# A change to a kernel

A Trainium2 kernel in raw Bass. Each change is traced through the code before it is run; then its result is given, and at the end why.

## The kernel

This version passes the check below. Parts that the changes do not touch are left out, as marked.

~~~python
import concourse.bass as bass
from concourse import mybir
from contextlib import ExitStack
FP32 = mybir.dt.float32
BF16 = mybir.dt.bfloat16
I32 = mybir.dt.int32
ALU = mybir.AluOpType
ACT = mybir.ActivationFunctionType
AX = mybir.AxisListType.X
class Chain:
    def __init__(self, engine, sem):
        self.engine, self.sem, self.base, self.k, self.closed = engine, sem, 0, 0, True
    def turn(self, i, per):
        if self.closed:
            self.start, self.closed = self.base, False
        self.at, self.k, self.per = i * per + self.start, 0, per
        return self
    def straight(self):
        self.start = self.at = self.base
        self.k, self.per, self.closed = 0, None, False
        return self
    def link(self, instruction):
        self.k += 1
        instruction.then_inc(self.sem, 1)
        self.engine.wait_ge(self.sem, self.at + self.k)
    def publish(self, instruction, sem, count):
        instruction.then_inc(sem, 1)
        self.engine.wait_ge(sem, count)
    def done(self, turns):
        assert self.per in (None, self.k), (self.k, self.per)
        self.base, self.closed = self.start + turns * self.k, True
def first_then_rest(engine, turns, body):
    body(0)
    with engine.Fori(1, turns) as i:
        body(i)
def gps_layer_kernel(nc, x, src, dst, gnn_w, gnn_al, gnn_ar, mix_wqkv, mix_mem, mix_wout, mix_bout,
                     mix_gout, mix_gpre, wr, br, ln_g, ln_b, w1, b1, w2, b2, out):
    P = 128
    N, D = x.shape
    E = src.shape[0]
    NT = (N + P - 1) // P
    LAST = N - (NT - 1) * P
    HEADS, HD = gnn_al.shape[1], gnn_al.shape[2]
    HP = HD + 1
    KC = D // P
    EP = 125
    EC = E // EP
# ... lines 48 to 54 stand in the diff
    assert TURNS <= P
    NSLOT = NG * G
    COLBITS = 13
    assert NT * P <= 1 << COLBITS
    PADCOL = NT * P - 1
    PADREC = (P << COLBITS) + PADCOL
    TW = HEADS * HP + 6
    SK = 10
    STURNS = EC // SK
    assert SK * STURNS == EC
    MH, MD, MM = mix_mem.shape[1], mix_mem.shape[2], mix_mem.shape[3]
    HID = MH * MD
    QW = 3 * HID
    NE, FH = w1.shape[0], w1.shape[2]
# ... lines 69 to 74 stand in the diff
    top = ExitStack()
    def sem(name):
        return top.enter_context(nc.semaphore(name))
    def sb(stack, name, shape, dt=FP32):
        return stack.enter_context(nc.sbuf_tensor(name, shape, dt))
    def pb(stack, name, shape, dt=FP32):
        return stack.enter_context(nc.psum_tensor(name, shape, dt))
    with top:
        X = sb(top, "X", [P, NT, D])
        ident = sb(top, "ident", [P, P])
        identb = sb(top, "identb", [P, P], BF16)
        iota_row = sb(top, "iota_row", [P, P])
        iota_i = sb(top, "iota_i", [P, 1], I32)
        iota_p = sb(top, "iota_p", [P, 1])
        ones = sb(top, "ones", [P, P])
        hl = sb(top, "hl", [P, NT, HEADS])
        start_row = sb(top, "start_row", [P, NT])
        block_of = sb(top, "block_of", [1, NG], I32)
        acc = sb(top, "acc", [P, NT, HEADS * HP])
# ... lines 94 to 96 left out
def binning_and_nodes(nc, v):
    P, N, D, E, NT, LAST, HEADS, HD, HP, KC = (v[k] for k in ("P", "N", "D", "E", "NT", "LAST", "HEADS", "HD", "HP", "KC"))
    EP, EC, G, NG, NSLOT, COLBITS, PADREC, SK, STURNS, TW = (v[k] for k in ("EP", "EC", "G", "NG", "NSLOT", "COLBITS", "PADREC", "SK", "STURNS", "TW"))
    MH, MD, MM, HID, QW, BIG, LN_EPS = (v[k] for k in ("MH", "MD", "MM", "HID", "QW", "BIG", "LN_EPS"))
    X, ident, identb, iota_row, iota_i, iota_p, ones, hl, start_row, block_of, acc = (v[k] for k in ("X", "ident", "identb", "iota_row", "iota_i", "iota_p", "ones", "hl", "start_row", "block_of", "acc"))
    sem, sb, pb, slots, table = v["sem"], v["sb"], v["pb"], v["slots"], v["table"]
    x = v["x"]
    LG = G.bit_length() - 1
    PAIR = MM
    with ExitStack() as s:
# ... lines 107 to 113 left out
        bin_f, mask, scan, rank = (edge_list(n) for n in range(3, 7))
        part = edge_list(0)
        counts = sb(s, "counts", [EP, NT])
        before = sb(s, "before", [EP, NT])
# ... lines 118 to 124 left out
        giota = sb(s, "giota", [NT, NG])
        reached = giota
        padrec = sb(s, "padrec", [P, NSLOT // P], I32)
        block_f = sb(s, "block_f", [1, NG])
        sl, sc, sd, spe, sdv, sfill = (sem(n) for n in ("edges_loaded", "constants_made", "list_chain", "counts_summed", "counts_ready", "slots_filled"))
        x_loaded = sem("x_loaded")
        with ExitStack() as s2:
            ps_before = pb(s2, "ps_before", [EP, 512])
            ps_total = pb(s2, "ps_total", [P, 512])
            ps_col = pb(s2, "ps_col", [P, 512])
            ps_block = pb(s2, "ps_block", [P, 512])
# ... lines 136 to 144 left out
            def _(act):
# ... lines 146 to 149 left out
                act.dma_start(X[0:LAST, NT - 1, :], x[(NT - 1) * P:N, :]).then_inc(x_loaded, 16)
                act.wait_ge(x_loaded, 16 * ((NT - 1 + 7) // 8 + 1))
            @block.gpsimd
            def _(pool):
# ... lines 154 to 156 left out
                pool.iota(giota[:], pattern=[[1, NG]], base=0, channel_multiplier=0, allow_small_or_imprecise_dtypes=True).then_inc(sc, 1)
# ... lines 158 to 161 left out
            def _(dve):
                c = Chain(dve, sd)
# ... lines 164 to 166 left out
                c.link(dve.tensor_copy(iota_p[:], iota_i[:]))
                c.link(dve.tensor_scalar(ident[:], iota_row[:], iota_p[:], None, ALU.is_equal))
                c.link(dve.tensor_copy(identb[:], ident[:]))
                c.link(dve.tensor_scalar(tri[:], iota_row[:], iota_p[:], None, ALU.is_gt))
                c.link(dve.tensor_single_scalar(bins_i, rows_i, 7, ALU.logical_shift_right))
                c.link(dve.tensor_copy(bin_f, bins_i))
                c.link(dve.tensor_scalar(bins_i, rows_i, P - 1, COLBITS, ALU.bitwise_and, ALU.logical_shift_left))
# ... lines 174 to 215 left out
            def _(pe):
# ... lines 217 to 223 left out
                pe.matmul(ps_block[0:1, 0:NG], ones[0:NT, 0:1], reached[:], start=True, stop=True).then_inc(spe, 1)
        nodes(nc, {**v, **locals()})
def nodes(nc, v):
    P, N, D, E, NT, LAST, HEADS, HD, HP, KC = (v[k] for k in ("P", "N", "D", "E", "NT", "LAST", "HEADS", "HD", "HP", "KC"))
    EP, EC, G, NG, NSLOT, COLBITS, PADREC, SK, STURNS, TW = (v[k] for k in ("EP", "EC", "G", "NG", "NSLOT", "COLBITS", "PADREC", "SK", "STURNS", "TW"))
    MH, MD, MM, HID, QW, BIG, LN_EPS = (v[k] for k in ("MH", "MD", "MM", "HID", "QW", "BIG", "LN_EPS"))
    X, ident, identb, iota_row, iota_i, iota_p, ones, hl, acc = (v[k] for k in ("X", "ident", "identb", "iota_row", "iota_i", "iota_p", "ones", "hl", "acc"))
    sem, sb, pb, slots, table, records, qkv = (v[k] for k in ("sem", "sb", "pb", "slots", "table", "records", "qkv"))
    GW = HEADS * HD
    with ExitStack() as s:
# ... lines 234 to 296 left out
        S = {n: sem(n) for n in names}
# ... lines 298 to 300 left out
        def _(sp):
            def turn(i, u):
                if not isinstance(i, int) or i > 0:
                    sp.wait_ge(S[f"scattered{u}"], i * 16 * SK)
                j = i * 2 + u
                sp.dma_start(staged[:, u, :, :], records[:, :, bass.ds(j * SK, SK)]).then_inc(S[f"records_staged{u}"], 16)
# ... lines 307 to 314 left out
        def _(pool):
            def turn(i, u):
                pool.wait_ge(S[f"records_staged{u}"], (i + 1) * 16)
                pool.sem_inc(S["records_taken"], 1)
                for k in range(SK):
                    pool.indirect_dma_start(slots, bass.IndirectOffsetOnAxis(staged[:, u, 0, k:k + 1], 0),
                                            staged[:, u, 1, k:k + 1], None).then_inc(S[f"scattered{u}"], 16)
# ... lines 322 to 329 left out
        def _(act):
# ... lines 331 to 353 left out
            def tile(i, u):
                t = i * 2 + u
                later = not isinstance(i, int) or i > 0
# ... lines 357 to 361 left out
                act.activation(xnt[:, u, :, :], ps_t[u][:], ACT.Copy).then_inc(S["xnt_ready"], 1)
# ... lines 363 to 365 left out
                act.activation(h_raw[:, u, :], ps_g[u][:, 0:GW], ACT.Copy).then_inc(S["h_copied"], 1)
                act.activation(qkv[:, bass.ds(t, 1), 0:QW].rearrange("p a c -> p (a c)"), ps_q[u][:, 0:QW], ACT.Copy,
                               scale=rms[:, bass.ds(t, 1)]).then_inc(S["qkv_kept"], 1)
# ... lines 369 to 376 left out
            act.activation(qkv[:, :, 0:HID], qkv[:, :, 0:HID], ACT.Exp).then_inc(S["q_exp"], 1)
            act.wait_ge(S["k_shifted"], 1)
            act.activation(mem_e, mem_k, ACT.Exp, bias=kmax[:, 1:2]).then_inc(S["mem_ready"], 1)
            def ktile_exp(i, u):
# ... lines 381 to 383 left out
                act.activation(ktile[:, u, :], qkv[:, bass.ds(t, 1), HID:2 * HID].rearrange("p a c -> p (a c)"), ACT.Exp).then_inc(S["k_exp"], 1)
# ... lines 385 to 389 left out
            def mix_tile(i, u):
# ... lines 391 to 394 left out
                act.activation(qt[:, u, :], ps_t[u][:, 0, :], ACT.Copy).then_inc(S["q_t_kept"], 1)
                act.wait_ge(S["mixed"], t + 1)
                act.activation(junk, ps_g[u][:, 0:D], ACT.Square, accum_out=n2[:, bass.ds(t, 1)]).then_inc(S["act_chain"], 1)
                act.activation(qkv[:, bass.ds(t, 1), HID:HID + D].rearrange("p a c -> p (a c)"), ps_g[u][:, 0:D], ACT.Copy).then_inc(S["mix_kept"], 1)
# ... lines 399 to 414 left out
        def _(dve):
# ... lines 416 to 442 left out
            for h in range(MH):
                ins = dve.tensor_scalar(blockm[:, h * MD:(h + 1) * MD], p5.to_broadcast([P, MD]), float(h), MD ** -0.5, ALU.is_equal, ALU.mult)
# ... lines 445 to 447 left out
            def tile(i, u):
                t = i * 2 + u
                later = not isinstance(i, int) or i > 0
# ... lines 451 to 464 left out
                for n in range(2):
                    ins = dve.tensor_tensor(prod[:, n * GW:(n + 1) * GW].rearrange("p (h c) -> p h c", h=HEADS), row_tile[:, u, :, 0:HD],
# ... lines 467 to 507 left out
            c.link(dve.tensor_tensor(res3, hr3, parts[:, :, 0:4], ALU.subtract))
            c.link(dve.tensor_copy(parts[:, :, 4:8], res3))
            c.link(dve.tensor_tensor(res3, res3, parts[:, :, 4:8], ALU.subtract))
# ... lines 511 to 520 left out
            def q_tile(i, u):
                t = i * 2 + u
                if not isinstance(i, int) or i > 0:
                    dve.wait_ge(S["q_t"], t - 1)
                sums = qsum[:, bass.ds(t * MH, MH)].unsqueeze(2).broadcast_to([P, MH, MD])
# ... lines 526 to 536 left out
            with dve.Fori(0, NT) as t:
                c.turn(t, 2)
# ... lines 539 to 544 left out
        def _(pe):
            def transposes(t, u):
                pe.wait_ge(S["normed"], t + 1)
                for k in range(KC):
                    ins = pe.transpose(ps_t[u][:, k, :], xn[:, u, k * P:(k + 1) * P], ident[:])
                ins.then_inc(S["transposed"], 1)
            def products(t, u):
# ... lines 552 to 554 left out
                for k in range(KC):
                    ins = pe.matmul(ps_q[u][:, 0:QW], xnt[:, u, k, :], w_all[:, k, GW:GW + QW], start=(k == 0), stop=(k == KC - 1))
                ins.then_inc(S["projected"], 1)
            def tile(i, u):
                t = i * 2 + u
                if not isinstance(i, int) or i > 0:
# ... lines 561 to 578 left out
            def context(i, u):
                t = i * 2 + u
                pe.wait_ge(S["k_exp"], t + 1)
                pe.matmul(ps_c[:, 0:HID + 1], ktile[:, u, :], qkv[:, bass.ds(t, 1), 2 * HID:3 * HID + 1].rearrange("p a c -> p (a c)"),
                          start=False, stop=isinstance(i, int) and t == NT - 1).then_inc(S["k_used"], 1)
# ... lines 584 to 593 left out
            pe.wait_ge(S["wc_kept"], 1)
            def mix_tile(i, u):
                t = i * 2 + u
                if not isinstance(i, int) or i > 0:
                    pe.wait_ge(S["q_t_kept"], t - 1)
                    pe.wait_ge(S["mix_kept"], t - 1)
                pe.wait_ge(S["q_scaled"], t + 1)
                pe.transpose(ps_t[u][:, 0, :], qs[:, u, :], ident[:]).then_inc(S["q_t"], 1)
                pe.wait_ge(S["q_t_kept"], t + 1)
                pe.matmul(ps_g[u][:, 0:D], qt[:, u, :], wc, start=True, stop=False)
                pe.matmul(ps_g[u][:, 0:D], ones[0:1, :], bout[0:1, :], start=False, stop=True).then_inc(S["mixed"], 1)
            def mix_pair(i):
                mix_tile(i, 0)
                mix_tile(i, 1)
# ... lines 608 to 615 stand in the diff
    TILES = UN * GT
    MAIN = TURNS // 16 * 16
    with ExitStack() as s:
        rank_t = sb(s, "rank_t", [TURNS, UN * G], BF16)
        columns = sb(s, "columns", [P, TURNS, TILES], I32)
        rank_e = sb(s, "rank_e", [P, TURNS, TILES])
        maxima = sb(s, "maxima", [P, NT, HEADS])
        pick = sb(s, "pick", [3 * HEADS, HEADS, P], BF16)
        with ExitStack() as s2:
            packed = sb(s2, "packed", [TURNS, UN * G], I32)
            packed_f = sb(s2, "packed_f", [TURNS, UN * G])
            shifted = sb(s2, "shifted", [TURNS, UN * G], I32)
            flat = sb(s2, "flat", [P, TURNS, TILES], I32)
            head_no = sb(s2, "head_no", [3 * HEADS, HEADS, P])
            part_i = sb(s2, "part_i", [P, 1], I32)
            part_f = sb(s2, "part_f", [P, 1])
            ps = [pb(s2, f"ps_slots{i}", [P, 512]) for i in range(UN)]
# ... lines 633 to 635 left out
            def _(sp):
                view = slots.rearrange("(i c) o -> i (c o)", i=TURNS)
                sp.dma_start(packed[0:MAIN, :], view[0:MAIN, :]).then_inc(loaded, 16)
                sp.dma_start(packed[MAIN:TURNS, :], view[MAIN:TURNS, :]).then_inc(loaded, 16)
            @block.gpsimd
            def _(pool):
                pool.iota(head_no[:], pattern=[[1, HEADS], [0, P]], base=0, channel_multiplier=0, allow_small_or_imprecise_dtypes=True).then_inc(made, 1)
                pool.memset(maxima[:], -BIG)
                pool.memset(acc[:], 0.0).then_inc(made, 1)
            @block.vector
            def _(dve):
                c = Chain(dve, chain)
# ... lines 648 to 651 left out
                c.link(dve.tensor_scalar(pick[:], head_no[:], part_f[0:3 * HEADS, :], None, ALU.is_equal))
                dve.wait_ge(loaded, 32)
                dve.tensor_copy(packed_f[:], packed[:]).then_inc(ready, 1)
                c.link(dve.tensor_single_scalar(shifted[:], packed[:], COLBITS, ALU.logical_shift_right))
                c.link(dve.tensor_copy(rank_t[:], shifted[:]))
                for u in range(UN):
                    dve.wait_ge(turned, u + 1)
                    c.link(dve.tensor_copy(flat[:, :, u * GT:(u + 1) * GT].rearrange("p i k -> p k i"),
                                           ps[u][:, 0:GT * TURNS].rearrange("p (k i) -> p k i", k=GT)))
                c.link(dve.tensor_single_scalar(columns[:], flat[:], (1 << COLBITS) - 1, ALU.bitwise_and))
                c.link(dve.tensor_single_scalar(flat[:], flat[:], COLBITS, ALU.logical_shift_right))
                c.link(dve.tensor_copy(rank_e[:], flat[:]))
                c.done(1)
            @block.tensor
            def _(pe):
                pe.wait_ge(ready, 1)
                for u in range(UN):
                    for k in range(GT):
                        ins = pe.transpose(ps[u][:, k * TURNS:(k + 1) * TURNS], packed_f[:, (u * GT + k) * P:(u * GT + k + 1) * P],
                                           ident[0:TURNS, 0:TURNS])
                    ins.then_inc(turned, 1)
# ... lines 673 to 719 stand in the diff
                    wait(pool, f"indices_staged{u}", i * 16 + 16)
                    wait(pool, "summed", (i - 1) * UN + u + 1)
# ... lines 722 to 825 stand in the diff
                c.link(dve.reciprocal(den, den))
                c.link(dve.tensor_tensor(a4[:, :, :, 0:HD], a4[:, :, :, 0:HD], den.unsqueeze(3).broadcast_to([P, NT, HEADS, HD]), ALU.mult))
                x4 = X[:, :, :].rearrange("p t (h c) -> p t h c", h=HEADS)
                c.link(dve.tensor_tensor(x4, x4, a4[:, :, :, 0:HD], ALU.add))
# ... lines 830 to 879 stand in the diff
    sem, sb, pb = v["sem"], v["sb"], v["pb"]
    w1, w2, wr, br, b1, b2, ln_g, ln_b, out = (v[k] for k in ("w1", "w2", "wr", "br", "b1", "b2", "ln_g", "ln_b", "out"))
    SG = 256
    ST = SG // P
    EG = (2 * NT * P + NE * (SG - 1)) // SG
    EG += EG % 2
    in_slots = nc.dram_tensor("in_slots", [EG * SG, D], FP32).ap()
    out_slots = nc.dram_tensor("out_slots", [EG * SG, D], FP32).ap()
    with ExitStack() as s:
        mean1, rstd1, mean2, rstd2 = (sb(s, n, [P, NT]) for n in ("mean1", "rstd1", "mean2", "rstd2"))
        slot_of = sb(s, "slot_of", [P, NT, 2])
        weight = sb(s, "weight", [P, NT, 2])
        expert_of = sb(s, "expert_of", [1, EG], I32)
# ... lines 893 to 895 left out
        with ExitStack() as s2:
# ... lines 897 to 915 left out
            ps_u = [pb(s2, f"ps_u{i}", [P, 512]) for i in range(2)]
            ps_l = [pb(s2, f"ps_l{i}", [P, 512]) for i in range(2)]
            ps_w = pb(s2, "ps_w", [P, 512])
            ps_s = pb(s2, "ps_s", [P, 512])
# ... lines 920 to 925 left out
            def _(sp):
# ... lines 927 to 934 left out
                rows = in_slots.shape[0]
                assert rows % P == 0
                n = 0
                for r in range(0, rows, FILL):
                    m = min(FILL, rows - r)
# ... lines 940 to 949 left out
            def _(act):
# ... lines 951 to 954 left out
                def tile(i, u):
                    t = i * 2 + u
                    act.wait_ge(S["u_turned"], t + 1)
                    if not isinstance(i, int) or i > 0:
                        act.wait_ge(S["logits_done"], t - 1)
                    act.activation(ut[:, u, :, :], ps_u[u][:, 0:D].rearrange("p (k c) -> p k c", k=KC), ACT.Copy).then_inc(S["ut_kept"], 1)
# ... lines 961 to 967 left out
                act.activation(prob[:], prob[:], ACT.Exp).then_inc(S["prob_made"], 1)
            @block.vector
            def _(dve):
                c = Chain(dve, S["f_chain"])
                def moments(mean, rstd, n):
                    c.link(dve.tensor_tensor(mean, stats[:, :, 1], stats[:, :, 4], ALU.add))
                    c.link(dve.tensor_tensor(rstd, stats[:, :, 1], stats[:, :, 4], ALU.subtract))
# ... lines 975 to 989 left out
                def tile(i, u):
                    t = i * 2 + u
                    later = not isinstance(i, int) or i > 0
# ... lines 993 to 1038 left out
                for e in range(NE):
                    ins = dve.tensor_tensor_scan(pos[:, :, e], rest[:, :, e], rest[:, :, e], before[:, e:e + 1], ALU.add, ALU.max)
# ... lines 1041 to 1053 left out
            def _(pe):
# ... lines 1055 to 1058 left out
                def tile(i, u):
# ... lines 1060 to 1063 left out
                    for k in range(KC):
                        ins = pe.transpose(ps_u[u][:, k * P:(k + 1) * P], u_tile[:, u, k * P:(k + 1) * P], ident[:])
                    ins.then_inc(S["u_turned"], 1)
# ... lines 1067 to 1078 left out
        with ExitStack() as s2:
# ... lines 1080 to 1085 left out
            def _(dve):
                def tile(i, u):
# ... lines 1088 to 1091 left out
                    dve.tensor_scalar(u_tile[:, u, :], X[:, tt, :].rearrange("p a c -> p (a c)"), mean1[:, tt], rstd1[:, tt],
                                      ALU.subtract, ALU.mult).then_inc(S["d_normed"], 1)
# ... lines 1094 to 1097 left out
                    dve.tensor_scalar(v_tile[:, u, :], u_tile[:, u, :], mean2[:, tt], rstd2[:, tt], ALU.subtract, ALU.mult).then_inc(S["d_ready"], 1)
# ... lines 1099 to 1117 left out
        with ExitStack() as s2:
# ... lines 1119 to 1130 left out
            def turns(engine, step):
                def turn(i):
                    step(i, 0)
                    step(i, 1)
                turn(0)
                with engine.Fori(1, EG // 2 - 1) as i:
                    turn(i)
                turn(EG // 2 - 1)
            def wait(engine, name, value):
                if not isinstance(value, int) or value > 0:
                    engine.wait_ge(S[name], value)
# ... lines 1142 to 1146 left out
            def _(sp):
                def step(i, u):
                    g = i * 2 + u
                    e = sp.value_load(expert_of[0:1, bass.ds(g, 1)], min_val=0, max_val=NE - 1)
                    wait(sp, "x_turned", g - 1)
                    sp.sem_inc(S["sp_passed"], 1)
                    sp.dma_start(slot_in[:, u, :, :], in_view[:, bass.ds(g, 1), :, :].rearrange("p a j c -> p (a j) c")).then_inc(S[f"slots_in{u}"], 16)
                    wait(sp, "hidden_done", (g - 1) * FC)
                    sp.sem_inc(S["sp_passed"], 1)
                    sp.dma_start(w1_sb[:, u, :, :], w1_view[:, bass.ds(e, 1), :, :].rearrange("p a k f -> p (a k) f")).then_inc(S[f"w1_in{u}"], 16)
                    wait(sp, "out_done", g - 1)
                    sp.sem_inc(S["sp_passed"], 1)
                    sp.dma_start(w2_sb[:, u, :, :], w2_view[:, bass.ds(e, 1), :, :].rearrange("p a k c -> p (a k) c")).then_inc(S[f"w2_in{u}"], 16)
                turns(sp, step)
            @block.scalar
            def _(act):
                def step(i, u):
                    g = i * 2 + u
                    e = act.value_load(expert_of[0:1, bass.ds(g, 1)], min_val=0, max_val=NE - 1)
                    wait(act, "x_turned", g + 1)
                    wait(act, "hidden_done", (g - 1) * FC)
                    for k in range(KC):
                        ins = act.activation(xt[:, u, k, :], ps_x[u][:, k, :], ACT.Identity, bias=gains[:, 1, bass.ds(e * KC + k, 1)],
                                             scale=gains[:, 0, bass.ds(e * KC + k, 1)])
                    ins.then_inc(S["xt_made"], 1)
                    wait(act, "out_done", g - 1)
                    for f in range(FC):
                        wait(act, "hidden_done", g * FC + f + 1)
                        act.activation(hid[:, u, f, :], ps_h[f % 2][:, 0:SG], ACT.Gelu, bias=b1t[:, bass.ds(e * FC + f, 1)]).then_inc(S["gelu_done"], 1)
                turns(act, step)
            @block.vector
            def _(dve):
                def step(i, u):
                    g = i * 2 + u
                    wait(dve, f"slots_out{u}", i * 16)
                    wait(dve, "out_done", g + 1)
                    dve.tensor_scalar(slot_out[:, u, :, :], ps_y[u][:], 1.0, None, ALU.mult).then_inc(S["out_kept"], 1)
                turns(dve, step)
            @block.gpsimd
            def _(pool):
                def step(i, u):
                    g = i * 2 + u
                    wait(pool, "out_kept", g + 1)
                    pool.dma_start(out_view[:, bass.ds(g, 1), :, :].rearrange("p a j c -> p (a j) c"), slot_out[:, u, :, :]).then_inc(S[f"slots_out{u}"], 16)
# ... lines 1191 to 1194 left out
            def _(pe):
                def turn_slots(i, u):
                    wait(pe, f"slots_in{u}", i * 16 + 16)
                    wait(pe, "xt_made", i * 2 + u - 1)
                    for k in range(KC):
                        for j in range(ST):
                            ins = pe.transpose(ps_x[u][:, k, j * P:(j + 1) * P], slot_in[:, u, j, k * P:(k + 1) * P], ident[:])
                    ins.then_inc(S["x_turned"], 1)
                turn_slots(0, 0)
                def step(i, u):
                    g = i * 2 + u
                    e = pe.value_load(expert_of[0:1, bass.ds(g, 1)], min_val=0, max_val=NE - 1)
                    wait(pe, f"w1_in{u}", i * 16 + 16)
                    wait(pe, "xt_made", g + 1)
                    for f in range(FC):
                        wait(pe, "gelu_done", g * FC + f - 1)
                        for k in range(KC):
                            ins = pe.matmul(ps_h[f % 2][:, 0:SG], w1_sb[:, u, k, f * P:(f + 1) * P], xt[:, u, k, :], start=(k == 0), stop=(k == KC - 1))
                        ins.then_inc(S["hidden_done"], 1)
                    if not isinstance(g, int) or g + 1 < EG:
                        turn_slots(i + (u + 1) // 2, (u + 1) % 2)
                    wait(pe, f"w2_in{u}", i * 16 + 16)
                    wait(pe, "out_kept", g - 1)
                    wait(pe, "gelu_done", g * FC + FC)
                    for j in range(ST):
                        for f in range(FC):
                            pe.matmul(ps_y[u][:, j, :], hid[:, u, f, j * P:(j + 1) * P], w2_sb[:, u, f, :], start=(f == 0), stop=False)
                        ins = pe.matmul(ps_y[u][:, j, :], ones[0:1, :], b2row[0:1, bass.ds(e * D, D)], start=False, stop=True)
                    ins.then_inc(S["out_done"], 1)
                turns(pe, step)
        with ExitStack() as s2:
            CB = 4
# ... lines 1227 to 1231 left out
            TURNS = NT // CB
            def wait(engine, name, value):
                if not isinstance(value, int) or value > 0:
                    engine.wait_ge(S[name], value)
            def turns(engine, step):
                def turn(i):
                    for u in range(CB):
                        step(i, u)
                first_then_rest(engine, TURNS, turn)
                for u in range(NT - TURNS * CB):
                    step(TURNS, u)
            @block.scalar
            def _(act):
                def step(i, u):
                    wait(act, f"c_in{u}", i * 32)
                    act.activation(slot_tile[:, u, :], slot_of[:, bass.ds(i * CB + u, 1), :].rearrange("p a c -> p (a c)"), ACT.Copy).then_inc(S[f"c_staged{u}"], 1)
# ... lines 1248 to 1250 left out
                def step(i, u):
                    wait(pool, f"c_staged{u}", i + 1)
                    wait(pool, "combined", (i - 1) * CB + u + 1)
                    pool.sem_inc(S["c_taken"], 1)
                    for n in range(2):
                        pool.indirect_dma_start(y[:, u, n, :], None, out_slots, bass.IndirectOffsetOnAxis(slot_tile[:, u, n:n + 1], 0)).then_inc(S[f"c_in{u}"], 16)
# ... lines 1257 to 1259 left out
                def step(i, u):
                    t = i * CB + u
                    xt_ = X[:, bass.ds(t, 1), :].rearrange("p a c -> p (a c)")
                    wait(dve, f"c_in{u}", i * 32 + 32)
                    dve.scalar_tensor_tensor(xt_, y[:, u, 0, :], weight[:, bass.ds(t, 1), 0], xt_, ALU.mult, ALU.add).then_inc(S["c_chain"], 1)
                    dve.wait_ge(S["c_chain"], t + 1)
                    dve.scalar_tensor_tensor(xt_, y[:, u, 1, :], weight[:, bass.ds(t, 1), 1], xt_, ALU.mult, ALU.add).then_inc(S["combined"], 1)
                turns(dve, step)
            @block.sync
            def _(sp):
# ... lines 1270 to 1276 left out
                sp.dma_start(out[(NT - 1) * P:N, :], X[0:LAST, NT - 1, :]).then_inc(S["stored"], 16)
# ... lines 1278 to 1299 left out
~~~

## The check

Each version is built for the chip and then run in the instruction-level simulator with its race detector on. The run must end, and the outputs must be finite and agree with the reference within bounds. A version can fail by a data race, a semaphore race, a deadlock, NaN or inf, wrong values, a read of memory that it has not written, or a refusal by the build. The simulator fills memory that was never written with NaN and refuses most reads of bytes that still belong to an earlier tile.

## Change 1, to the kernel above

~~~diff
--- before.py
+++ after.py
@@ -48,7 +48,7 @@
     assert EP * EC == E
     GT = 4
     G = GT * P
-    UN = 4
+    UN = 6
     NG = (E + NT * (G - 1)) // G
     TURNS = (NG + UN - 1) // UN
     NG = TURNS * UN
@@ -69,6 +69,7 @@
     FC = FH // P
     FT = 4
     BIG = 1e30
+    FAR = 2.0 ** 100
     LN_EPS = 1e-5
     slots = nc.dram_tensor("slots", [NSLOT, 1], I32).ap()
     table = nc.dram_tensor("table", [NT * P, TW], FP32).ap()
@@ -608,8 +609,8 @@
             first_then_rest(pe, NT // 2, mix_pair)
             mix_tile(NT // 2, 0)
 def attention(nc, v):
-    P, N, D, NT, HEADS, HD, HP, G, GT, NG, UN, TURNS, COLBITS, TW, BIG = (v[k] for k in (
-        "P", "N", "D", "NT", "HEADS", "HD", "HP", "G", "GT", "NG", "UN", "TURNS", "COLBITS", "TW", "BIG"))
+    P, N, D, NT, HEADS, HD, HP, G, GT, NG, UN, TURNS, COLBITS, TW, BIG, FAR = (v[k] for k in (
+        "P", "N", "D", "NT", "HEADS", "HD", "HP", "G", "GT", "NG", "UN", "TURNS", "COLBITS", "TW", "BIG", "FAR"))
     X, ident, identb, iota_row, iota_i, iota_p, ones, hl, block_of, acc = (v[k] for k in (
         "X", "ident", "identb", "iota_row", "iota_i", "iota_p", "ones", "hl", "block_of", "acc"))
     sem, sb, pb, slots, table = v["sem"], v["sb"], v["pb"], v["slots"], v["table"]
@@ -673,47 +674,54 @@
         with ExitStack() as s2:
             indices = sb(s2, "indices", [P, UN, GT], I32)
             rows = sb(s2, "rows", [P, UN, GT, TW])
+            far = sb(s2, "far", [P, 2, G], BF16)
             in_row_t = sb(s2, "in_row_t", [P, 2, G])
-            not_row = sb(s2, "not_row", [P, 2, G], BF16)
             in_row = sb(s2, "in_row", [P, 2, GT, P])
             logits_t = sb(s2, "logits_t", [3 * HEADS, 2, G], BF16)
+            masked = sb(s2, "masked", [P, HEADS, G], BF16)
             largest = sb(s2, "largest", [P, HEADS])
             bound = sb(s2, "bound", [P, HEADS])
             row_side = sb(s2, "row_side", [P, 2, 2 * HEADS])
-            delta = sb(s2, "delta", [P, 2, HEADS])
-            scale = sb(s2, "scale", [P, 2, HEADS])
+            delta = sb(s2, "delta", [P, 3, HEADS])
+            scale = sb(s2, "scale", [P, 3, HEADS])
             logit = sb(s2, "logit", [P, GT, HEADS])
-            ps_max = pb(s2, "ps_max", [P, HEADS, G])
+            far_off = sb(s2, "far_off", [P, 1])
+            ps_pick = pb(s2, "ps_pick", [P, HEADS, G])
             ps_rank = pb(s2, "ps_rank", [P, G])
-            ps_edge = pb(s2, "ps_edge", [P, 512])
-            ps_sum = pb(s2, "ps_sum", [P, 512])
-            ps_lt = pb(s2, "ps_lt", [3 * HEADS, 2 * G], BF16)
+            ps_sum = pb(s2, "ps_sum", [P, 2, 512])
+            ps_shared = pb(s2, "ps_shared", [P, 512])
+            ps_lt = ps_shared[0:3 * HEADS, 0:G // 2].bitcast(BF16)
+            ps_edge = ps_shared[:, G // 2:G // 2 + GT * 2 * HEADS]
             names = ([f"indices_staged{u}" for u in range(UN)] + [f"gathered{u}" for u in range(UN)] +
-                     ["indices_taken", "staging_passed", "rank_broadcast", "in_row_t_made", "not_row_made", "in_row_made", "logits_turned", "logits_t_kept",
-                      "masked", "largest_found", "attention_chain", "row_side_made", "delta_made", "scale_made", "edge_side_done",
-                      "logit_made", "exp_made", "messages_made", "summed", "acc_scaled", "acc_added"])
+                     ["indices_taken", "staging_passed", "far_off_made", "rank_broadcast", "far_made", "in_row_t_made", "in_row_made",
+                      "logits_turned", "logits_t_kept", "picked", "largest_found", "edge_chain", "row_chain", "row_side_made", "delta_made",
+                      "scale_made", "edge_side_done", "logit_made", "exp_made", "messages_made", "summed", "acc_scaled", "acc_added"])
             S = {n: sem(n) for n in names}
             block = s2.enter_context(nc.Block())
             def wait(engine, name, value):
                 if not isinstance(value, int) or value > 0:
                     engine.wait_ge(S[name], value)
-            def turns(engine, step):
+            def turns(engine, step, ahead):
                 def turn(i):
                     for u in range(UN):
                         step(i, u)
+                for u in range(-ahead, 0):
+                    step(0, u)
                 turn(0)
                 with engine.Fori(1, TURNS - 1) as i:
                     turn(i)
                 turn(TURNS - 1)
             def exists(g):
-                return not isinstance(g, int) or g < NG
+                return not isinstance(g, int) or 0 <= g < NG
+            def later(i, u, n):
+                return i + (u + n) // UN, (u + n) % UN
             @block.sync
             def _(sp):
                 def step(i, u):
                     wait(sp, f"gathered{u}", i * 16 * GT)
                     sp.sem_inc(S["staging_passed"], 1)
                     sp.dma_start(indices[:, u, :], columns[:, bass.ds(i, 1), u * GT:(u + 1) * GT].rearrange("p a k -> p (a k)")).then_inc(S[f"indices_staged{u}"], 16)
-                turns(sp, step)
+                turns(sp, step, 0)
             @block.gpsimd
             def _(pool):
                 def step(i, u):
@@ -722,104 +730,115 @@
                     pool.sem_inc(S["indices_taken"], 1)
                     for k in range(GT):
                         pool.indirect_dma_start(rows[:, u, k, :], None, table, bass.IndirectOffsetOnAxis(indices[:, u, k:k + 1], 0)).then_inc(S[f"gathered{u}"], 16)
-                turns(pool, step)
+                turns(pool, step, 0)
             @block.scalar
             def _(act):
-                def turn_logits(g, u):
+                def keep_logits(g, u):
                     wait(act, "logits_turned", g + 1)
-                    wait(act, "masked", g - 1)
-                    act.activation(logits_t[:, u % 2, :], ps_lt[:, 0:G], ACT.Copy).then_inc(S["logits_t_kept"], 1)
-                def mask(g, u):
-                    wait(act, "in_row_t_made", g + 1)
-                    wait(act, "masked", g - 1)
-                    act.activation(not_row[:, u % 2, :], in_row_t[:, u % 2, :], ACT.Copy, bias=-BIG, scale=BIG).then_inc(S["not_row_made"], 1)
-                turn_logits(0, 0)
-                mask(0, 0)
-                turn_logits(1, 1)
+                    wait(act, "picked", (g - 1) * HEADS)
+                    act.activation(logits_t[:, u % 2, :], ps_lt, ACT.Copy).then_inc(S["logits_t_kept"], 1)
+                def row_masks(g, u):
+                    wait(act, "rank_broadcast", g + 1)
+                    wait(act, "largest_found", (g - 1) * HEADS)
+                    act.activation(far[:, u % 2, :], ps_rank[:], ACT.Abs, bias=far_off[:], scale=FAR).then_inc(S["far_made"], 1)
+                    wait(act, "far_made", g + 1)
+                    wait(act, "edge_side_done", g - 1)
+                    act.activation(in_row_t[:, u % 2, :], far[:, u % 2, :], ACT.Relu, bias=1.0, scale=-1.0).then_inc(S["in_row_t_made"], 1)
+                act.wait_ge(S["far_off_made"], 1)
                 def step(i, u):
                     g = i * UN + u
-                    wait(act, "delta_made", g + 1)
-                    wait(act, "acc_scaled", g - 1)
-                    act.activation(scale[:, u % 2, :], delta[:, u % 2, :], ACT.Exp).then_inc(S["scale_made"], 1)
+                    if exists(g):
+                        wait(act, "logit_made", g + 1)
+                        heads = rows[:, u, :, 0:HEADS * HP].rearrange("p k (h c) -> p k h c", h=HEADS)
+                        act.activation(heads[:, :, :, HD], logit[:], ACT.Exp).then_inc(S["exp_made"], 1)
                     if exists(g + 1):
-                        mask(g + 1, u + 1)
-                    wait(act, "logit_made", g + 1)
-                    heads = rows[:, u, :, 0:HEADS * HP].rearrange("p k (h c) -> p k h c", h=HEADS)
-                    act.activation(heads[:, :, :, HD], logit[:], ACT.Exp).then_inc(S["exp_made"], 1)
+                        wait(act, "delta_made", g + 2)
+                        wait(act, "acc_scaled", g - 1)
+                        act.activation(scale[:, (u + 1) % 3, :], delta[:, (u + 1) % 3, :], ACT.Exp).then_inc(S["scale_made"], 1)
+                    if exists(g + 3):
+                        keep_logits(g + 3, u + 3)
                     if exists(g + 2):
-                        turn_logits(g + 2, u)
-                turns(act, step)
+                        row_masks(g + 2, u + 2)
+                turns(act, step, 3)
             @block.vector
             def _(dve):
-                def row_mask(i, u):
-                    g = i * UN + u
-                    wait(dve, "rank_broadcast", g + 1)
+                c = Chain(dve, S["edge_chain"])
+                r = Chain(dve, S["row_chain"])
+                dve.tensor_scalar(far_off[:], iota_p[:], -FAR, None, ALU.mult).then_inc(S["far_off_made"], 1)
+                def maximum(g, u, b):
+                    for h in range(HEADS):
+                        wait(dve, "picked", g * HEADS + h + 1)
+                        if h == 0:
+                            wait(dve, "far_made", g + 1)
+                        dve.tensor_tensor_reduce(masked[:, h, :], ps_pick[:, h, :], far[:, u % 2, :], 1.0, -BIG, ALU.subtract, ALU.max,
+                                                 largest[:, h:h + 1]).then_inc(S["largest_found"], 1)
+                def new_row_side(g, u, b):
+                    r.turn(g, 3)
+                    left = hl[:, bass.ds(b, 1), :].rearrange("p a h -> p (a h)")
+                    so_far = maxima[:, bass.ds(b, 1), :].rearrange("p a h -> p (a h)")
+                    new = row_side[:, u % 2, HEADS:2 * HEADS]
                     wait(dve, "edge_side_done", g - 1)
-                    wait(dve, "not_row_made", g - 1)
-                    dve.tensor_scalar(in_row_t[:, u % 2, :], ps_rank[:], iota_p[:], None, ALU.is_equal).then_inc(S["in_row_t_made"], 1)
+                    dve.tensor_scalar(row_side[:, u % 2, 0:HEADS], left, 1.0, None, ALU.mult)
+                    wait(dve, "largest_found", (g + 1) * HEADS)
+                    r.link(dve.tensor_tensor(bound[:], largest[:], left, ALU.add))
+                    r.link(dve.scalar_tensor_tensor(bound[:], bound[:], 0.2, bound[:], ALU.mult, ALU.max))
+                    dve.tensor_tensor(new, bound[:], so_far, ALU.max).then_inc(S["row_side_made"], 1)
+                    wait(dve, "row_side_made", g + 1)
+                    wait(dve, "scale_made", g - 2)
+                    dve.tensor_tensor(delta[:, u % 3, :], so_far, new, ALU.subtract).then_inc(S["delta_made"], 1)
+                    wait(dve, "delta_made", g + 1)
+                    r.link(dve.tensor_scalar(so_far, new, 1.0, None, ALU.mult))
+                def edge_logits(g, u):
+                    c.turn(g, 2)
+                    heads = rows[:, u, :, 0:HEADS * HP].rearrange("p k (h c) -> p k h c", h=HEADS)
+                    edge = ps_edge.rearrange("p (k c) -> p k c", k=GT)
+                    wait(dve, "edge_side_done", g + 1)
+                    wait(dve, "exp_made", g)
+                    c.link(dve.tensor_tensor(logit[:], heads[:, :, :, HD], edge[:, :, 0:HEADS], ALU.add))
+                    c.link(dve.scalar_tensor_tensor(logit[:], logit[:], 0.2, logit[:], ALU.mult, ALU.max))
+                    dve.tensor_tensor(logit[:], logit[:], edge[:, :, HEADS:2 * HEADS], ALU.subtract).then_inc(S["logit_made"], 1)
                 def edge_mask(i, u):
-                    g = i * UN + u
-                    wait(dve, "summed", g - 1)
+                    wait(dve, "summed", i * UN + u - 1)
                     rank = rank_e[:, bass.ds(i, 1), u * GT:(u + 1) * GT].rearrange("p a k -> p (a k)").unsqueeze(2).broadcast_to([P, GT, P])
                     dve.tensor_tensor(in_row[:, u % 2, :, :], iota_row[:].unsqueeze(1).broadcast_to([P, GT, P]), rank, ALU.is_equal).then_inc(S["in_row_made"], 1)
+                def messages(g, u):
+                    heads = rows[:, u, :, 0:HEADS * HP].rearrange("p k (h c) -> p k h c", h=HEADS)
+                    wait(dve, "exp_made", g + 1)
+                    dve.tensor_tensor(heads[:, :, :, 0:HD], heads[:, :, :, 0:HD],
+                                      heads[:, :, :, HD:HP].broadcast_to([P, GT, HEADS, HD]), ALU.mult).then_inc(S["messages_made"], 1)
                 def accumulate(g, u, b):
                     a = acc[:, bass.ds(b, 1), :].rearrange("p a c -> p (a c)")
                     a4 = acc[:, bass.ds(b, 1), :].rearrange("p a (h c) -> p (a h) c", h=HEADS)
                     wait(dve, "scale_made", g + 1)
                     wait(dve, "acc_added", g)
-                    dve.tensor_tensor(a4, a4, scale[:, u % 2, :].unsqueeze(2).broadcast_to([P, HEADS, HP]), ALU.mult).then_inc(S["acc_scaled"], 1)
+                    dve.tensor_tensor(a4, a4, scale[:, u % 3, :].unsqueeze(2).broadcast_to([P, HEADS, HP]), ALU.mult).then_inc(S["acc_scaled"], 1)
                     wait(dve, "acc_scaled", g + 1)
                     wait(dve, "summed", g + 1)
-                    dve.tensor_tensor(a, a, ps_sum[:, 0:HEADS * HP], ALU.add).then_inc(S["acc_added"], 1)
-                c = Chain(dve, S["attention_chain"])
-                row_mask(0, 0)
-                edge_mask(0, 0)
-                blocks = {}
+                    dve.tensor_tensor(a, a, ps_sum[:, u % 2, 0:HEADS * HP], ALU.add).then_inc(S["acc_added"], 1)
+                def block_number(g):
+                    return dve.value_load(block_of[0:1, bass.ds(g, 1)], min_val=0, max_val=NT - 1)
+                blocks = {0: block_number(0)}
                 def step(i, u):
                     g = i * UN + u
                     if u == 0:
-                        for n in range(UN):
-                            blocks[n] = dve.value_load(block_of[0:1, bass.ds(g + n, 1)], min_val=0, max_val=NT - 1)
-                        if not isinstance(g, int) or g > 0:
-                            blocks[-1] = dve.value_load(block_of[0:1, bass.ds(g - 1, 1)], min_val=0, max_val=NT - 1)
-                    b = blocks[u]
-                    c.turn(g, 5)
-                    left = hl[:, bass.ds(b, 1), :].rearrange("p a h -> p (a h)")
-                    so_far = maxima[:, bass.ds(b, 1), :].rearrange("p a h -> p (a h)")
-                    new = row_side[:, u % 2, HEADS:2 * HEADS]
-                    wait(dve, "masked", g + 1)
-                    dve.tensor_reduce(largest[:], ps_max[:], AX, ALU.max).then_inc(S["largest_found"], 1)
-                    dve.tensor_scalar(row_side[:, u % 2, 0:HEADS], left, 1.0, None, ALU.mult)
-                    wait(dve, "largest_found", g + 1)
-                    c.link(dve.tensor_tensor(bound[:], largest[:], left, ALU.add))
-                    c.link(dve.scalar_tensor_tensor(bound[:], bound[:], 0.2, bound[:], ALU.mult, ALU.max))
-                    dve.tensor_tensor(new, bound[:], so_far, ALU.max).then_inc(S["row_side_made"], 1)
-                    wait(dve, "row_side_made", g + 1)
-                    wait(dve, "scale_made", g - 1)
-                    dve.tensor_tensor(delta[:, u % 2, :], so_far, new, ALU.subtract).then_inc(S["delta_made"], 1)
-                    wait(dve, "delta_made", g + 1)
-                    c.link(dve.tensor_scalar(so_far, new, 1.0, None, ALU.mult))
-                    if not isinstance(g, int) or g > 0:
-                        accumulate(g - 1, u + 1, blocks[u - 1])
+                        for n in range(-1, UN + 1):
+                            if exists(g + n):
+                                blocks[n] = block_number(g + n)
                     if exists(g + 1):
-                        row_mask(i + (u + 1) // UN, (u + 1) % UN)
-                    heads = rows[:, u, :, 0:HEADS * HP].rearrange("p k (h c) -> p k h c", h=HEADS)
-                    edge = ps_edge[:, 0:GT * 2 * HEADS].rearrange("p (k c) -> p k c", k=GT)
-                    wait(dve, "edge_side_done", g + 1)
-                    c.link(dve.tensor_tensor(logit[:], heads[:, :, :, HD], edge[:, :, 0:HEADS], ALU.add))
-                    c.link(dve.scalar_tensor_tensor(logit[:], logit[:], 0.2, logit[:], ALU.mult, ALU.max))
-                    dve.tensor_tensor(logit[:], logit[:], edge[:, :, HEADS:2 * HEADS], ALU.subtract).then_inc(S["logit_made"], 1)
+                        maximum(g + 1, u + 1, blocks[u + 1])
+                    if exists(g):
+                        edge_logits(g, u)
                     if exists(g + 1):
-                        edge_mask(i + (u + 1) // UN, (u + 1) % UN)
-                    wait(dve, "exp_made", g + 1)
-                    dve.tensor_tensor(heads[:, :, :, 0:HD], heads[:, :, :, 0:HD],
-                                      heads[:, :, :, HD:HP].broadcast_to([P, GT, HEADS, HD]), ALU.mult).then_inc(S["messages_made"], 1)
-                    if u == UN - 1:
-                        blocks[-1] = b
-                turns(dve, step)
+                        new_row_side(g + 1, u + 1, blocks[u + 1])
+                    if exists(g):
+                        edge_mask(i, u)
+                        messages(g, u)
+                    if exists(g - 1):
+                        accumulate(g - 1, u - 1, blocks[u - 1])
+                turns(dve, step, 1)
                 accumulate(NG - 1, UN - 1, blocks[UN - 1])
                 wait(dve, "acc_added", NG)
-                c.turn(NG, 5)
+                c.turn(NG, 2)
                 den = maxima[:]
                 a4 = acc[:, :, :].rearrange("p t (h c) -> p t h c", h=HEADS)
                 c.link(dve.tensor_scalar(den, a4[:, :, :, HD], 1e-16, None, ALU.add))
@@ -830,50 +849,51 @@
             @block.tensor
             def _(pe):
                 def broadcast_rank(i, u):
-                    g = i * UN + u
-                    wait(pe, "in_row_t_made", g)
+                    wait(pe, "far_made", i * UN + u)
                     pe.matmul(ps_rank[:], identb[0:TURNS, bass.ds(i, 1)].broadcast_to([TURNS, P]), rank_t[:, u * G:(u + 1) * G],
                               start=True, stop=True).then_inc(S["rank_broadcast"], 1)
                 def turn_logits(i, u):
                     g = i * UN + u
                     wait(pe, f"gathered{u}", i * 16 * GT + 16 * GT)
                     wait(pe, "logits_t_kept", g)
+                    wait(pe, "logit_made", g - 2)
                     for k in range(GT):
                         ins = pe.transpose(ps_lt[:, k * P:(k + 1) * P], rows[:, u, k, HEADS * HP:TW].bitcast(BF16), identb[:])
                     ins.then_inc(S["logits_turned"], 1)
-                def mask_logits(g, u):
+                def pick_logits(g, u):
                     wait(pe, "logits_t_kept", g + 1)
-                    wait(pe, "not_row_made", g + 1)
-                    wait(pe, "largest_found", g)
                     for h in range(HEADS):
-                        pe.matmul(ps_max[:, h, :], pick[:, h, :], logits_t[:, u % 2, :], start=True, stop=False)
-                        ins = pe.matmul(ps_max[:, h, :], identb[:], not_row[:, u % 2, :], start=False, stop=True)
-                    ins.then_inc(S["masked"], 1)
-                broadcast_rank(0, 0)
-                turn_logits(0, 0)
-                mask_logits(0, 0)
-                broadcast_rank(0, 1)
-                turn_logits(0, 1)
-                def step(i, u):
-                    g = i * UN + u
+                        wait(pe, "largest_found", (g - 1) * HEADS + h + 1)
+                        pe.matmul(ps_pick[:, h, :], pick[:, h, :], logits_t[:, u % 2, :], start=True, stop=True).then_inc(S["picked"], 1)
+                def row_to_edge(g, u):
                     wait(pe, "row_side_made", g + 1)
+                    wait(pe, "in_row_t_made", g + 1)
                     wait(pe, "logit_made", g)
+                    kept = g + 3 if not isinstance(g, int) else min(g + 3, NG)
+                    wait(pe, "logits_t_kept", kept)
                     for k in range(GT):
                         ins = pe.matmul(ps_edge[:, k * 2 * HEADS:(k + 1) * 2 * HEADS], in_row_t[:, u % 2, k * P:(k + 1) * P], row_side[:, u % 2, :],
                                         start=True, stop=True)
                     ins.then_inc(S["edge_side_done"], 1)
-                    if exists(g + 1):
-                        mask_logits(g + 1, u + 1)
+                def sum_rows(g, u):
                     wait(pe, "messages_made", g + 1)
-                    wait(pe, "acc_added", g)
+                    wait(pe, "acc_added", g - 1)
                     for k in range(GT):
-                        ins = pe.matmul(ps_sum[:, 0:HEADS * HP], in_row[:, u % 2, k, :], rows[:, u, k, 0:HEADS * HP],
+                        ins = pe.matmul(ps_sum[:, u % 2, 0:HEADS * HP], in_row[:, u % 2, k, :], rows[:, u, k, 0:HEADS * HP],
                                         start=(k == 0), stop=(k == GT - 1))
                     ins.then_inc(S["summed"], 1)
+                def step(i, u):
+                    g = i * UN + u
+                    if exists(g + 3):
+                        turn_logits(*later(i, u, 3))
                     if exists(g + 2):
-                        broadcast_rank(i + (u + 2) // UN, (u + 2) % UN)
-                        turn_logits(i + (u + 2) // UN, (u + 2) % UN)
-                turns(pe, step)
+                        pick_logits(g + 2, u + 2)
+                        broadcast_rank(*later(i, u, 2))
+                    if exists(g + 1):
+                        row_to_edge(g + 1, u + 1)
+                    if exists(g):
+                        sum_rows(g, u)
+                turns(pe, step, 3)
 def experts(nc, v):
     P, N, D, NT, LAST, KC, NE, FH, FC, LN_EPS = (v[k] for k in ("P", "N", "D", "NT", "LAST", "KC", "NE", "FH", "FC", "LN_EPS"))
     X, ident, identb, iota_row, iota_i, iota_p, ones = (v[k] for k in ("X", "ident", "identb", "iota_row", "iota_i", "iota_p", "ones"))
~~~

### Trace

1. The hunks, in order.
- `UN` 4 to 6: changes `TURNS`, `NG`, `TILES`, `rows`, `indices` and the `ps_slots` list (6 banks of 8).
- Adds `FAR = 2**100` and passes it into `attention`.
- Buffers: adds `far`, `masked`, `far_off`; `delta` and `scale` get 3 slots. PSUM: `ps_pick` [P,HEADS,G], `ps_rank`, `ps_sum` [P,2,512], `ps_shared`, with `ps_lt` and `ps_edge` as views of `ps_shared`. New semaphores; `turns` gains a prologue `ahead`.
- Act: `keep_logits`, `row_masks`, prologue 3.
- Dve: `maximum`, `new_row_side`, `edge_logits`, `edge_mask`, `messages`, `accumulate`, two chains, prologue 1.
- Pe: `turn_logits` for g+3, `pick_logits` and `broadcast_rank` for g+2, `row_to_edge` for g+1, `sum_rows` for g.

2. PSUM space. `res3` is used with `parts[:, :, 0:4]`, which gives HEADS = 4. `ps_pick` takes 4 banks, `ps_rank` 1, `ps_sum` 2, `ps_shared` 1: 8 of 8. `ps_lt` covers bytes 0 to 1023 (512 bf16), `ps_edge` columns 256 to 287. The bytes are disjoint but the bank is one. `u % 2` and `u % 3` agree with g because 6 divides by both. `GT * TURNS <= 512` follows from `TURNS <= P`.

3. Program order at step s. Pe: turn(s+3), pick(s+2), rank(s+2), row_to_edge(s+1), sum(s). Act: exp(s), scale(s+1), keep(s+3), masks(s+2). Dve: maximum(s+1), edge_logits(s), new_row_side(s+1), edge_mask(s), messages(s), accumulate(s-1).

4. Does the prologue hang? Pe s=-3: turn(0) needs only `gathered0` at 64; act keep(0) follows. Pe s=-2: turn(1), then pick(0) with waits `(0-1)*4+h+1` = -3 to 0, all skipped, then rank(0). Act s=-2: keep(1), masks(0). Pe s=-1: turn(2) needs `logits_t_kept` 2, met. pick(1) needs `largest_found` 1 to 4 from maximum(0), which needs `picked` 4 and `far_made` 1, both made. row_to_edge(0) needs `row_side_made` 1 and `logits_t_kept` 3; keep(2) stands in act s=-1 behind scale(0), which waits `delta_made` 1 from new_row_side(0), whose waits are met. The prologue runs through.

5. A middle trip. Pe turn(s+3) waits `logit_made` s+1, that is edge_logits(s), which needs row_to_edge(s) from pe step s-1 and maximum(s+1), whose pick was in step s-1. row_to_edge(s+1) needs keep(s+3), behind exp(s) and scale(s+1); scale(s+1) waits `acc_scaled` s, accumulate(s-1)? The call is at step index s with `wait(act, "acc_scaled", g - 1)`, so the value is s-1: accumulate(s-2), done in dve step s-1. Pool gathers group s+3 after `summed` reaches s+3-6+1 = s-2, already met. No cycle forms. On the last trips `kept = min(g + 3, NG)` caps at NG; the loop body stops at turn `TURNS - 2`, where g+3 exists.

6. The shared bank, four users: pe turn (write), act keep (read), pe row_to_edge (write), dve edge_logits (read). The Trainium skill, PSUM — Partial Sum Buffer, states that two engines on one bank and quadrant collide even at disjoint columns, read against read included. turn(g) waits `logit_made` g-2, so edge_logits(g-3) is finished. keep(g) waits `logits_turned` g+1. row_to_edge(g-2) waits `logits_t_kept` g+1, after keep(g). edge_logits(g-2) waits `edge_side_done` g-1. turn(g+1) waits `logit_made` g-1. The four take strict turns, each by a semaphore.

7. `ps_pick`: pick(g) head h waits `largest_found` (g-1)*4+h+1, the read of that bank by maximum(g-1); maximum waits `picked` g*4+h+1. Each head has a bank to itself. `ps_rank`: rank(g) waits `far_made` g; only act reads it. `ps_sum` slot g%2: sum(g) waits `acc_added` g-1, the add of g-2, and the add waits `summed` g+1.

8. `far`, `in_row_t`, `logits_t`. far(g) waits `largest_found` (g-1)*4, the readers of g-2 on dve. The act reader, Relu(g-2), lies behind `picked`-free order only, but keep(g+1) precedes masks(g), and waits `logits_turned` g+2; turn(g+1) follows row_to_edge(g-2), which waited `in_row_t_made` g-1. That chain closes it. Relu(g) waits `edge_side_done` g-1, the last reader of the slot. keep(g) waits `picked` (g-1)*4.

9. `delta`, `scale`, `row_side`, `logit`. delta(g) waits `scale_made` g-2, the reader g-3 of that slot. scale(g+1) waits `acc_scaled` g-1, the multiply of group g-2, which is the slot's reader. `row_side` waits `edge_side_done` g-1; its unlinked copy of `left` precedes the instruction that raises `row_side_made` on the same queue. edge_logits(g) waits `exp_made` g before rewriting `logit`. exp(g) overwrites `heads[..., HD]` after `logit_made` g+1.

10. `in_row`: edge_mask(g) writes slot g%2 after `summed` g-1. sum(g) waits `messages_made` g+1 and never `in_row_made`. messages(g) is the next instruction on the dve queue, which the Trainium skill, PSUM — Partial Sum Buffer, calls strict FIFO for VectorE; its engine-attached increment fires at completion and is what pe waits on.

11. The new buffer `masked`. maximum(g) head h writes `masked[:, h, :]` and `largest[:, h]`; nothing reads `masked`. Is the rewrite at g+1 ordered? new_row_side(g) waits `largest_found` (g+1)*4 and precedes maximum(g+1) on dve, so all four writes are complete. The read of `largest` by `bound` is linked with a wait in `r.link`. Both orders hold.

12. Chains. `r.turn(g, 3)` has three links, counts 3g+1 to 3g+3. `c.turn(g, 2)` has two; the tail `c.turn(NG, 2)` starts at 2·NG and its printed four links continue upward by one each. `den = maxima` is written after the last `r.link`. The loop-time reload of `blocks[-1]` to `blocks[6]` happens at each u == 0; the final turn reloads -1 to 5, which covers `blocks[UN - 1]`.

13. Values. `far = |rank·2^100 − p·2^100|` is 0 on a match and at least 2^100 otherwise; the largest, 128·2^100 = 2^107, is finite in bf16. Relu(1 − far) gives 1 or 0. pick − far is about −1.27e30 off-row, below the seed −1e30, so an empty row keeps −BIG. The leaky bound gives −2e29; delta is −8e29 and Exp gives 0 against a zero `acc`. In row_to_edge 0 times −2e29 stays finite. The bf16 `masked` output could round the maximum if the accumulator followed it; the Trainium skill does not say, and a rounded maximum is used on both sides of the softmax. `ps_pick` is the only PSUM input of `tensor_tensor_reduce`; its builder signature is not printed.

14. Growth with UN. `NG` rounds up to a multiple of 6, and `ps_block[0:1, 0:NG]` needs NG ≤ 512, which `TURNS <= P` alone does not give; E is not printed. TURNS shrinks, and `packed[MAIN:TURNS]` is empty if TURNS is a multiple of 16. These numbers cannot be formed from the printed lines. Registers rise by a few loaded block numbers.

15. Weighing. The printed lines show no hang, no unordered bank pair and no non-finite value. The riskiest new access is the shared bank of `ps_lt` and `ps_edge`, closed by `wait(pe, "logit_made", g - 2)` and `wait(pe, "logits_t_kept", kept)`. Remaining risk lies in the `in_row` order through the queue and in the build of `tensor_tensor_reduce`. The forecast is a pass.

Verdict before the run: it passes the check (chance of passing: 62 in 100).

### Result

The version passed the check.

## Why change 1 passed

A near version failed with a data race:

~~~text
PsumBankConflict: PSUM bank conflict (core 0): Activation READ(ps_shared) and the earlier PE WRITE(ps_shared) both use PSUM bank 7, partitions 0-31, and nothing orders them: the earlier instruction is PE instruction #552 and engine Activation is only synchronized with PE instructions through #548.
Prior Instruction I-3424 :  PE Matmult out=[dt.float32@ps_shared_set+280:[[512, 128], [1, 8]]] in=[dt.float32@row_side_set:[[16, 128], [1, 8]], dt.float32@in_row_t_set+384:[[1024, 128], [1, 128]]] start_tensor_calc=True stop_tensor_calc=True tile_size=(128, 128) tile_position=(0, 0)  update:S[edge_side_done]++1
[cut]
~~~

From that version to this one:

~~~diff
--- before.py
+++ after.py
@@ -756,8 +756,8 @@
                         wait(act, "acc_scaled", g - 1)
                         act.activation(scale[:, (u + 1) % 3, :], delta[:, (u + 1) % 3, :], ACT.Exp).then_inc(S["scale_made"], 1)
+                    if exists(g + 3):
+                        keep_logits(g + 3, u + 3)
                     if exists(g + 2):
                         row_masks(g + 2, u + 2)
-                    if exists(g + 3):
-                        keep_logits(g + 3, u + 3)
                 turns(act, step, 3)
             @block.vector
@@ -857,4 +857,5 @@
                     wait(pe, f"gathered{u}", i * 16 * GT + 16 * GT)
                     wait(pe, "logits_t_kept", g)
+                    wait(pe, "logit_made", g - 2)
                     for k in range(GT):
                         ins = pe.transpose(ps_lt[:, k * P:(k + 1) * P], rows[:, u, k, HEADS * HP:TW].bitcast(BF16), identb[:])
@@ -869,4 +870,6 @@
                     wait(pe, "in_row_t_made", g + 1)
                     wait(pe, "logit_made", g)
+                    kept = g + 3 if not isinstance(g, int) else min(g + 3, NG)
+                    wait(pe, "logits_t_kept", kept)
                     for k in range(GT):
                         ins = pe.matmul(ps_edge[:, k * 2 * HEADS:(k + 1) * 2 * HEADS], in_row_t[:, u % 2, k * P:(k + 1) * P], row_side[:, u % 2, :],
@@ -882,9 +885,9 @@
                 def step(i, u):
                     g = i * UN + u
+                    if exists(g + 3):
+                        turn_logits(*later(i, u, 3))
                     if exists(g + 2):
                         pick_logits(g + 2, u + 2)
                         broadcast_rank(*later(i, u, 2))
-                    if exists(g + 3):
-                        turn_logits(*later(i, u, 3))
                     if exists(g + 1):
                         row_to_edge(g + 1, u + 1)
~~~

The change puts `ps_lt` and `ps_edge` into one bank, `ps_shared`; before it they were separate PSUM tensors. The deciding rule is the one that step 6 cites: two engines on one bank and quadrant collide even at disjoint columns. The message applies the same rule.

In the near version the write I-3424 raises `edge_side_done` at `ps_shared_set+280`, which is column 256 + 3·8: the last matmul of `row_to_edge`. The Activation read of `ps_shared` is `keep_logits`, the only one printed. It waits `logits_turned`, which orders it after the transposes (likely #548) but not against #552.

`wait(pe, "logits_t_kept", kept)` closes this: `row_to_edge(g)` starts only after `keep_logits(g + 2)` has finished. The next copy, `keep_logits(g + 3)`, waits for transposes issued after those matmuls, and the Trainium skill, TensorE: Matmul & The Clock Gate, states that matmuls finish in program order.

`wait(pe, "logit_made", g - 2)` guards the sibling pair, the transposes against the VectorE read of `ps_edge`. Its removal alone is not run. The diff also moves `keep_logits` ahead of `row_masks` and `turn_logits` ahead of `pick_logits`; neither move orders the reported pair, and neither is run alone. The pass is a simulator result and settles nothing about the chip.

The trace in hindsight. Step 6 decided it: it put the four users of `ps_shared` in turn and named both waits, and the near version's message is the `keep_logits` and `row_to_edge` pair it listed. Two steps were loose. In step 13, about −1.27e30 holds only for a rank one away from the partition; farther ranks lie lower, still below the seed. The chain of step 8 has no `keep_logits(g + 1)` for the last group; there the wait on `rank_broadcast` closes it, since `broadcast_rank(g)` also follows `row_to_edge(g - 2)`.

Step 2 inferred HEADS = 4 from `parts[:, :, 0:4]`; the message's `[1, 8]` and bank 7 confirm it. Step 14 rested on unprinted `E`, and step 13 on the unprinted signature of `tensor_tensor_reduce`. The pass settles both for these inputs, and shows any rounding of the maximum stays within bounds. Step 10, the `in_row` order through the VectorE queue, and the unlinked `row_side` copy of step 9 were accepted by the race detector; on a chip they are not run.

To carry over. When a change packs two PSUM tensors into one bank as views, list every engine that touches the bank and find a semaphore order for each cross-engine pair in both directions, even where the columns are disjoint.
